# A change to a kernel

A Trainium2 kernel in raw Bass. Each change is traced through the code before it is run; then its result is given, and at the end why.

## The inputs

From the reference program:

~~~python
kernel_name = 'mk_lm_tower_d1_tok_ids1024_r4_835627'
~~~

The reference program's inputs, by name, type and shape:

~~~text
x: int32 [4, 512]
L0_tok_weight: float32 [256, 50257]
L0_tok_bias: float32 [256]
L0_attn_Wq: float32 [256, 128]
L0_attn_Wk: float32 [256, 128]
L0_attn_Wv: float32 [256, 256]
L0_attn_Wgk1: float32 [256, 16]
L0_attn_Wgk2: float32 [16, 128]
L0_attn_bgk2: float32 [128]
L0_attn_Wg: float32 [256, 256]
L0_attn_gnw: float32 [16]
L0_attn_Wo: float32 [256, 256]
L0_ffn_wq: float32 [256, 256]
L0_ffn_wk: float32 [256, 256]
L0_ffn_wv: float32 [256, 256]
L0_ffn_wo: float32 [256, 256]
L0_ffn_w_router: float32 [256, 8]
L0_ffn_wg: float32 [8, 256, 704]
L0_ffn_wu: float32 [8, 256, 704]
L0_ffn_wd: float32 [8, 704, 256]
L0_ffn_g1: float32 [256]
L0_ffn_g2: float32 [256]
~~~

## The kernel

This version passes the check below. Parts that the changes do not touch are left out, as marked.

~~~python
from contextlib import ExitStack
import numpy as np
import concourse.bass as bass
from concourse import mybir
ALU = mybir.AluOpType
ACT = mybir.ActivationFunctionType
AX = mybir.AxisListType
F32 = mybir.dt.float32
F16 = mybir.dt.float16
I32 = mybir.dt.int32
P = 128
B, T, D = 4, 512, 256
KC = D // P
TT = T // P
NT = B * TT
H = 16
DK, DV = 8, 16
HPG, G = 4, 4
LOW = 16
SUB = 64
HD = 16
UH, U = 8, B * H // 8
VW = UH * (HD + 1) + 32 - (HD + 1)
ST = 64
X, HID, TOP = 8, 704, 2
HC = [(c * P, min(P, HID - c * P)) for c in range(-(-HID // P))]
XT = (NT * P * TOP + X * (P - 1)) // P
ROWS = XT * P
W_SCALE = 256.0
DC, DQ = 2, len(HC) // 2
NEVER = -60000.0
def shape_constants():
    i = np.arange(P)
    inv = 1.0 / 10000.0 ** (np.arange(0, HD, 2, dtype=np.float32) / HD)
    ang = np.einsum("i,j->ij", np.arange(T, dtype=np.float32), inv)
    cos = np.cos(np.concatenate([ang, ang], -1)).astype(np.float32)
    sin = np.sin(np.concatenate([ang, ang], -1)).astype(np.float32)
    sin[:, :HD // 2] *= -1
    tile = lambda a: np.ascontiguousarray(a.reshape(TT, P, HD).transpose(1, 0, 2).reshape(P, -1))
    gate = np.ones(T, np.float32)
    gate[::SUB] = 0
    rows = H * DK
    e_reset = np.ones((X, NT), np.float32)
    e_reset[:, 0] = 0
    f = lambda a: np.ascontiguousarray(a, np.float32)
    parts = [
        ("ident", f(np.eye(P))),
        ("upto", f(i[:, None] <= i[None, :])),
        ("before", f(i[:, None] < i[None, :])),
        ("ones", f(np.ones((P, P)))),
        ("cos", tile(cos)), ("sin", tile(sin)),
        ("powers", f(np.broadcast_to(np.float32(-0.5), (P, TT * H)))),
        ("rank8", f(np.broadcast_to(X - np.arange(X), (P, X)))),
        ("ereset", f(np.broadcast_to(e_reset.reshape(-1), (P, X * NT)))),
        ("xreset", f(np.broadcast_to(np.float32([0] + [1] * (X - 1)), (P, X)))),
        ("eps", f(np.full((P, 1), 1e-5))), ("eps6", f(np.full((P, 1), 1e-6))), ("eps11", f(np.full((P, 1), 1e-11))),
        ("count", f(np.broadcast_to(i, (P, P)))),
        ("token", f(i[:, None] + P * np.arange(NT)[None, :])),
    ]
    heads = i // DV
    first = [
        ("subreset", f(np.broadcast_to(gate, (P, T)))),
        ("headblock", f(np.arange(rows)[:, None] // DK == np.arange(H * DV)[None, :] // DV)),
        ("headmean", f((heads[:, None] == heads[None, :]) / DV)),
        ("headmask", f((np.arange(rows)[:, None] // DK) % HPG == np.arange(HPG)[None, :])),
    ]
    half = [
        ("ident16", np.eye(P)),
        ("future_k", np.where(i[None, :] > i[:, None], NEVER, 0)),
        ("future_q", np.where(i[:, None] > i[None, :], NEVER, 0)),
    ]
    return packed(parts), packed(first), packed([(n, a.astype(np.float16)) for n, a in half])
def packed(parts):
    at, where = 0, {}
    for name, a in parts:
        where[name] = (at, a.shape[1])
        at += a.shape[1]
    return np.ascontiguousarray(np.concatenate([a for _, a in parts], 1)), where
UNROLL = True
CONST, CONST_FIRST, CONST_HALF = shape_constants()
class Arena:
    def __init__(self, tensor, words):
        self.tensor, self.words, self.at = tensor, words, 0
    def take(self, *shape, dtype=F32):
        n = int(np.prod(shape))
        words = n if dtype != F16 else n // 2
        assert self.at + words <= self.words, (self.at, words, self.words)
        ap = self.tensor[:, self.at:self.at + words]
        self.at += words
        if dtype != F32:
            ap = ap.bitcast(dtype)
        if len(shape) > 1:
            names = "abcd"[:len(shape)]
            ap = ap.rearrange(f"p ({' '.join(names)}) -> p {' '.join(names)}",
                              **{k: v for k, v in zip(names, shape)})
        return ap
def spread(ap, axis, n):
    ap = ap.unsqueeze(axis)
    shape = list(ap.shape)
    shape[axis] = n
    return ap.broadcast_to(shape)
def nds(t):
    return bass.ds(t, 1)
def repeat(eng, n, body):
    if UNROLL:
        for i in range(n):
            body(i)
    else:
        with eng.Fori(0, n) as i:
            body(i)
class Order:
    def __init__(self, eng, sem, base=0):
        self.eng, self.sem, self.base, self.n = eng, sem, base, 0
    def after(self, ins):
        self.n += 1
        ins.then_inc(self.sem, 1)
        self.eng.wait_ge(self.sem, self.base + self.n)
def linear_attention(nc, ctx, s):
    ar = Arena(s.scratch, s.scratch_words)
# ... lines 120 to 152 left out
    sem = {n: ctx.enter_context(nc.semaphore("gla_" + n)) for n in names}
    block = ctx.enter_context(nc.Block())
    @block.gpsimd
    def _(eng):
        eng.wait_ge(s.ids_in, 16)
        for t in range(NT):
            nc.gpsimd.indirect_dma_start(
                out=s.h[:, t, :], out_offset=None, in_=s.table,
                in_offset=bass.IndirectOffsetOnAxis(ap=s.ids[:, t:t + 1], axis=0),
            ).then_inc(s.rows_in[t // TT], 16)
        eng.wait_ge(s.const_in, 48)
        o = Order(eng, sem["pool"])
        for b in range(B):
            eng.wait_ge(sem["mv"], b + 1)
            if b:
                eng.wait_ge(sem["xn"], b * TT)
            o.after(eng.tensor_scalar(rstd, mv[:, :, 1], 1e-5, None, ALU.add))
            eng.tensor_tensor(rstd, rstd, c("powers")[:, 0:TT], ALU.pow).then_inc(sem["rstd"], 1)
    @block.scalar
    def _(eng):
        eng.wait_ge(s.const_in, 48)
        o = Order(eng, sem["act"])
        def x_and_low_rank(b):
            for k in range(KC):
                eng.wait_ge(sem["xTp"], b * KC + k + 1)
                eng.activation(xT[:, k, :], ps[:, k, :], ACT.Copy).then_inc(sem["xT"], 1)
            eng.wait_ge(sem["z1p"], b + 1)
            eng.activation(z1T[0:LOW, :], ps[0:LOW, 6, :], ACT.Copy).then_inc(sem["z1"], 1)
        def decays(b):
            eng.wait_ge(sem["zb"], b + 1)
            o.after(eng.activation(e1, zb, ACT.Abs))
            o.after(eng.activation(e1, e1, ACT.Exp, scale=-1.0))
            eng.activation(e1, e1, ACT.Ln, bias=1.0).then_inc(sem["lsig"], 1)
            for t in range(TT):
                eng.wait_ge(sem["vp"], b * 2 + t // 2 + 1)
                eng.activation(v_of(t), ps[:, t // 2, t % 2 * D:(t % 2 + 1) * D].rearrange(
                    "p (a j d) -> p a j d", j=2, d=DV), ACT.Copy).then_inc(sem["v"], 1)
            eng.wait_ge(sem["ls"], b + 1)
            eng.activation(e_in, ls, ACT.Exp, scale=1.0 / 16).then_inc(sem["exps"], 1)
            eng.activation(e_inv, ls, ACT.Exp, scale=-1.0 / 16).then_inc(sem["exps"], 1)
            eng.wait_ge(sem["dout"], b + 1)
            eng.activation(e_out, e_out, ACT.Exp, scale=1.0 / 16).then_inc(sem["exps"], 1)
            eng.wait_ge(sem["ksTp"], b + 1)
            eng.activation(ksT, ps[:, 0, :].rearrange("p (t n) -> p t n", t=TT), ACT.Copy).then_inc(sem["ksT"], 1)
            for k in range(KC):
                eng.wait_ge(sem["gp"], b * KC + k + 1)
                if k:
                    eng.wait_ge(sem["sg"], b * KC + k)
                else:
                    eng.wait_ge(sem["kst"], b + 1)
                eng.activation(th, ps[:, 6 + k, :], ACT.Tanh, scale=0.5).then_inc(sem["th"], 1)
        def one_over_rms(b):
            for k in range(KC):
                eng.wait_ge(sem["msp"], b * KC + k + 1)
                eng.activation(ogT[:, k, :], ps[:, 2 + k, :], ACT.Ln, bias=c("eps")).then_inc(sem["ln"], 1)
            for k in range(KC):
                eng.wait_ge(sem["ln"], b * KC + k + 1)
                eng.activation(ogT[:, k, :], ogT[:, k, :], ACT.Exp, scale=-0.5).then_inc(sem["rinv"], 1)
        x_and_low_rank(0)
        for b in range(B):
            decays(b)
            for k in range(KC):
                eng.wait_ge(sem["oT"], b + 1)
                if b:
                    eng.wait_ge(sem["yp"], b * 2)
                eng.activation(ogT[:, k, :], oT(k), ACT.Square).then_inc(sem["sq"], 1)
            if b + 1 < B:
                x_and_low_rank(b + 1)
            one_over_rms(b)
# ... lines 222 to 224 left out
        def transposes(b):
            for k in range(KC):
                for t in range(TT):
                    if k == 0:
                        eng.wait_ge(sem["xn"], b * TT + t + 1)
                    m = eng.transpose(ps[:, k, t * P:(t + 1) * P], xn[:, t, k * P:(k + 1) * P], c("ident"))
                m.then_inc(sem["xTp"], 1)
        def project(bank, w, n, name):
            for k in range(KC):
                m = eng.matmul(ps[0:n, bank, :], w[:, k, :], xT[:, k, :], start=k == 0, stop=k == KC - 1)
            m.then_inc(sem[name], 1)
        def gate_projections(b):
            eng.wait_ge(s.gla_w_in, s.gla_w_n)
            eng.wait_ge(sem["xT"], (b + 1) * KC)
            project(6, s.wgk1, LOW, "z1p")
# ... lines 240 to 299 left out
        def mean_squares(b):
            for k in range(KC):
                eng.wait_ge(sem["sq"], b * KC + k + 1)
                eng.matmul(ps[:, 2 + k, :], c("headmean"), ogT[:, k, :], start=True, stop=True)\
                   .then_inc(sem["msp"], 1)
# ... lines 305 to 326 left out
    def _(eng):
# ... lines 328 to 332 left out
        def moments(b):
# ... lines 334 to 336 left out
            for t in range(TT):
                eng.bn_stats(stats[:, t, :], s.h[:, b * TT + t, :]).then_inc(sem["dve"], 1)
            o.n += TT
            eng.wait_ge(sem["dve"], o.n)
            for t in range(TT):
                m = eng.bn_aggr(mv[:, t, :], stats[:, t, :])
                if t < TT - 1:
                    m.then_inc(sem["dve"], 1)
            o.n += TT - 1
            eng.wait_ge(sem["dve"], o.n)
            m.then_inc(sem["mv"], 1)
        def layernorm(b):
# ... lines 349 to 352 left out
            for t in range(TT):
                eng.tensor_scalar(xn[:, t, :], s.h[:, b * TT + t, :], mv[:, t, 0:1], rstd[:, t:t + 1],
                                  ALU.subtract, ALU.mult).then_inc(sem["xn"], 1)
        def gate_bias(b):
            eng.wait_ge(sem["gkp"], b + 1)
            eng.tensor_scalar(zb, ps[:, 7, :], s.bgk2, None, ALU.add).then_inc(sem["zb"], 1)
        def queries_and_keys(b):
# ... lines 360 to 365 left out
            eng.tensor_tensor(e_out.rearrange("p (a n) -> p a n", n=SUB),
                              ls_s[:, :, SUB - 1:SUB].broadcast_to([P, T // SUB, SUB]), ls_s,
                              ALU.subtract).then_inc(sem["dout"], 1)
            ei, ev, eo = (x.rearrange("p (t n) -> p t n", n=P) for x in (e_in, e_inv, e_out))
            eng.wait_ge(sem["exps"], b * 3 + 2)
# ... lines 371 to 393 left out
        def gate(b):
            for k in range(KC):
                eng.wait_ge(sem["th"], b * KC + k + 1)
                eng.scalar_tensor_tensor(sg[:, k, :], th, 1.0, ps[:, 6 + k, :], ALU.add, ALU.mult)\
                   .then_inc(sem["sg"], 1)
                eng.wait_ge(sem["sg"], b * KC + k + 1)
        def chunks(b):
            for t in range(TT):
                for g in range(G):
# ... lines 403 to 408 left out
                    if g == 1 and t < TT - 1:
# ... lines 410 to 417 left out
                        eng.wait_ge(sem["sadd"], b * (TT - 1) + t + 1)
                if b + 1 < B and t == 1:
                    moments(b + 1)
                if b + 1 < B and t == 2:
                    layernorm(b + 1)
        def normalise(b):
            for k in range(KC):
                eng.wait_ge(sem["rinv"], b * KC + k + 1)
                o.after(eng.scalar_tensor_tensor(ogT[:, k, :], oT(k), s.gnw_half, ogT[:, k, :], ALU.mult, ALU.mult))
                eng.tensor_tensor(ogT[:, k, :], ogT[:, k, :], sg[:, k, :], ALU.mult).then_inc(sem["og"], 1)
        def add_outputs(b):
            for i in range(2):
                eng.wait_ge(sem["yp"], b * 2 + i + 1)
                hh = s.h[:, b * TT + 2 * i:b * TT + 2 * i + 2, :]
                eng.tensor_tensor(hh, hh, ps[:, 4 + i, :].rearrange("p (t d) -> p t d", t=2),
                                  ALU.add).then_inc(sem["h"], 1)
# ... lines 434 to 446 left out
def softmax_attention(nc, ctx, s):
    ar = Arena(s.scratch, s.scratch_words)
# ... lines 449 to 467 left out
    junk = ar.take(D)
    stage = ar.take(2, HID)
    ps, c = s.psum, s.const
    OUT, TAIL, MAXB, STK = 3, 4, 5, 7
    at = {0: 0, 1: 4, 3: 7, 2: 8}
    names = ["mv", "rn", "n1", "n1Tp", "n1T", "pj", "va", "qkr", "rope", "hi", "stk", "sTp", "stT", "mp", "mx",
             "neg", "s2Tp", "q2T", "pp", "exp", "pv", "oq", "oqTp", "on", "oTp", "oT", "yp", "x", "g", "ssq", "r2",
             "n2", "nTp", "nT", "lp", "lg", "split", "w0", "w1", "dve", "act", "pool"]
    sem = {n: ctx.enter_context(nc.semaphore("att_" + n)) for n in names}
    block = ctx.enter_context(nc.Block())
    has_next = lambda u: u + 1 < U
    new_sequence = lambda u: u >= 0 and u % 2 == 0 and u // 2 + 1 < B
    closing = lambda u: u >= 2 and u % 2 == 0
    routing_turn = lambda u: u >= 3 and u % 2
    @block.gpsimd
    def _(eng):
        o = Order(eng, sem["pool"])
        def split(n):
            eng.wait_ge(sem[f"w{n % 2}"], 16 * (n // 2 + 1))
            w, w16 = stage[:, n % 2, :], (s.wg, s.wu)[n % 2]
            o.after(eng.tensor_scalar(w, w, W_SCALE, None, ALU.mult))
            o.after(eng.tensor_copy(w16[:, n // 2, 0, :], w))
            eng.tensor_tensor(w16[:, n // 2, 1, :], w, w16[:, n // 2, 0, :], ALU.subtract).then_inc(sem["split"], 1)
        def norm_factors(b):
            eng.wait_ge(sem["mv"], b + 1)
            eng.tensor_scalar(rn[:, b, 0, :], mv[:, b, :, 1], 1e-5, None, ALU.add).then_inc(sem["pool"], 1)
            eng.tensor_scalar(rn[:, b, 1, :], mv[:, b, :, 1], 1.0 + 1e-6, 1e-11, ALU.mult, ALU.add)\
               .then_inc(sem["pool"], 1)
            o.n += 2
            eng.wait_ge(sem["pool"], o.n)
            r = rn[:, b].rearrange("p a t -> p (a t)")
            eng.tensor_tensor(r, r, c("powers")[:, 0:2 * TT], ALU.pow).then_inc(sem["rn"], 1)
        def rms_factors(b):
            eng.wait_ge(sem["ssq"], (b + 1) * TT)
            o.after(eng.tensor_scalar(r2, ssq, 1.0 / D, 1e-6, ALU.mult, ALU.add))
            eng.tensor_tensor(r2, r2, c("powers")[:, 0:TT], ALU.pow).then_inc(sem["r2"], 1)
        chunks = iter(range(2 * X * KC))
        def splits(n):
            for _ in range(n):
                split(next(chunks))
        norm_factors(0)
        for u in range(-1, U):
            splits(1 if u in (-1, U - 1) else 2)
            if new_sequence(u):
                norm_factors(u // 2 + 1)
            splits(1 if u in (-1, U - 1) else 2)
            if closing(u):
                rms_factors(u // 2 - 1)
        rms_factors(B - 1)
    @block.sync
    def _(eng):
        def store_tokens(b):
            eng.wait_ge(sem["n2"], (b + 1) * TT)
            eng.dma_start(s.tokens[b * TT * P:(b + 1) * TT * P, :].rearrange("(t p) d -> p t d", p=P),
                          s.n2[:, b * TT:(b + 1) * TT, :]).then_inc(s.tokens_out, 16)
        for n in range(2 * X * KC):
            if n >= 2:
                eng.wait_ge(sem["split"], n - 1)
            eng.dma_start(stage[:, n % 2, :], s.wgu_dram[n % 2][n // 2]).then_inc(sem[f"w{n % 2}"], 16)
            if n in (18, 26):
                store_tokens((n - 18) // 8)
        for b in range(2, B):
            store_tokens(b)
    @block.scalar
    def _(eng):
        o = Order(eng, sem["act"])
        def n1_out(b, k):
            eng.wait_ge(sem["n1Tp"], b * KC + k + 1)
            eng.activation(n1T[:, k, :], ps[:, STK, :], ACT.Copy).then_inc(sem["n1T"], 1)
        def v_and_high(u, t):
            n = u * TT + t
            eng.wait_ge(sem["qkr"], n + 1)
            if u >= 2:
                eng.wait_ge(sem["pv"], (u - 1) * UH)
            hv = lambda a: a.rearrange("p (h d) -> p h d", d=HD)
            eng.activation(vh[:, u % 2, t, :, 0:HD], hv(ps[:, MAXB + t % 2, 2 * UH * HD:3 * UH * HD]), ACT.Copy)\
               .then_inc(sem["va"], 1)
            eng.wait_ge(sem["rope"], n + 1)
            if u:
                eng.wait_ge(sem["s2Tp"], u * 2)
            two = lambda a: a.rearrange("p h (j d) -> p h j d", d=HD)
            q, k = hv(qk[:, t % 2, 0:UH * HD]), hv(qk[:, t % 2, UH * HD:2 * UH * HD])
            eng.activation(two(sq[:, t, :, 0:2 * HD]), spread(q, 2, 2), ACT.Copy, scale=HD ** -0.5)\
               .then_inc(sem["hi"], 1)
            eng.activation(two(sk[:, t, :, 0:3 * HD])[:, :, 0:3:2, :], spread(k, 2, 2), ACT.Copy)\
               .then_inc(sem["hi"], 1)
        def stacks_out(u, t):
            eng.wait_ge(sem["sTp"], u * TT + t + 1)
            both = ps[:, STK, :].bitcast(F16).rearrange("p (s a n) -> p s a n", s=2, n=P)
            for i, dst in enumerate((qT, kT)):
                eng.activation(dst[:, u % 2, :, t * P:(t + 1) * P], both[:, i], ACT.Copy).then_inc(sem["stT"], 1)
        def shifted_q_out(u, ts):
            for t in ts:
                eng.wait_ge(sem["s2Tp"], u * 2 + t // 2 + 1)
                two = ps[:, (TAIL, STK)[t // 2], :].bitcast(F16).rearrange("p (s a n) -> p s a n", s=2, n=P)
                eng.activation(qT[:, u % 2, :, t * P:(t + 1) * P], two[:, t % 2], ACT.Copy).then_inc(sem["q2T"], 1)
        def exponentials(u, h):
            n = u * UH + h
            eng.wait_ge(sem["pp"], n + 1)
            if n >= 2:
                eng.wait_ge(sem["pv"], n - 1)
            src = ps[:, 0:3, :].rearrange("p a n -> p (a n)")[:, 0:10 * P]
            eng.activation(pT[:, n % 2, :], src, ACT.Exp).then_inc(sem["exp"], 1)
        def quad_out(quad):
            eng.wait_ge(sem["pv"], 4 * (quad + 1))
            if quad:
                eng.wait_ge(sem["oqTp"], quad)
            eng.activation(oq, ps[:, OUT, :], ACT.Copy).then_inc(sem["oq"], 1)
        def tail_out(name, b, k):
            eng.wait_ge(sem[name + "p"], b * KC + k + 1)
            if name == "oT" and b:
                eng.wait_ge(sem["lp"], b)
            if name == "nT":
                eng.wait_ge(sem["yp"], (b + 1) * 2)
            eng.activation(oT[:, k, :], ps[:, TAIL, :], ACT.Copy).then_inc(sem[name], 1)
        def squares(b):
            eng.wait_ge(sem["g"], (b + 1) * 2)
            for t in range(TT):
                eng.activation(junk, x[:, t, :], ACT.Square, accum_out=ssq[:, t:t + 1]).then_inc(sem["ssq"], 1)
                eng.wait_ge(sem["ssq"], b * TT + t + 1)
        def turn(u):
            def step(h):
                if u >= 0:
                    exponentials(u, h)
# ... lines 592 to 644 left out
    def _(eng):
# ... lines 646 to 730 left out
                eng.wait_ge(sem["on"], quad)
# ... lines 732 to 735 left out
            eng.wait_ge(sem["on"], 4 * (b + 1))
# ... lines 737 to 748 left out
        def n2_up(b, k):
            eng.wait_ge(sem["n2"], (b + 1) * TT)
            if k:
                eng.wait_ge(sem["nT"], b * KC + k)
            for t in range(TT):
                m = eng.transpose(ps[:, TAIL, t * P:(t + 1) * P], s.n2[:, b * TT + t, k * P:(k + 1) * P], c("ident"))
            m.then_inc(sem["nTp"], 1)
        def router(b):
            eng.wait_ge(sem["nT"], (b + 1) * KC)
# ... lines 758 to 764 left out
            def step(h):
                if u >= 0:
                    if h < UH - 1:
                        scores(u, h + 1)
                    weighted_values(u, h)
# ... lines 770 to 790 left out
                eng.wait_ge(sem["on"], 2 * u)
# ... lines 792 to 813 left out
                eng.wait_ge(sem["on"], 2 * u + 1)
                output_projection(u // 2 - 1, 1)
            if routing_turn(u):
                eng.wait_ge(sem["on"], 2 * u + 1)
# ... lines 818 to 831 left out
                    eng.wait_ge(sem["on"], 2 * u + 1)
# ... lines 833 to 856 left out
    def _(eng):
# ... lines 858 to 861 left out
        def moments(b):
            for t in range(TT):
                eng.bn_stats(stats[:, t, :], s.h[:, b * TT + t, :]).then_inc(sem["dve"], 1)
            o.n += TT
            eng.wait_ge(sem["dve"], o.n)
            for t in range(TT):
                m = eng.bn_aggr(mv[:, b, t, :], stats[:, t, :])
                if t < TT - 1:
                    m.then_inc(sem["dve"], 1)
            o.n += TT - 1
            m.then_inc(sem["mv"], 1)
            eng.wait_ge(sem["mv"], b + 1)
            eng.wait_ge(sem["dve"], o.n)
        def normalised(b, factor, out, done):
            for t in range(TT):
                eng.tensor_scalar(out[:, t, :], s.h[:, b * TT + t, :], mv[:, b, t, 0:1], rn[:, b, factor, t:t + 1],
                                  ALU.subtract, ALU.mult).then_inc(sem[done], 1)
        def rmsnormed(b):
            eng.wait_ge(sem["rn"], b + 1)
            normalised(b, 1, s.n2[:, b * TT:(b + 1) * TT, :], "n1")
        def rotate(u, t):
            n = u * TT + t
            eng.wait_ge(sem["pj"], n + 1)
            if n >= 2:
                eng.wait_ge(sem["hi"], 2 * (n - 1))
            qkp = v3(ps[:, MAXB + t % 2, 0:2 * UH * HD])
            cos, sin = (c(name)[:, t * HD:(t + 1) * HD] for name in ("cos", "sin"))
# ... lines 889 to 896 left out
        def low_halves(u, t):
            n = u * TT + t
            eng.wait_ge(sem["hi"], 2 * n + 2)
            o.after(eng.memset(sq[:, t, :, 3 * HD:3 * HD + 1], 0.0))
            o.after(eng.scalar_tensor_tensor(sq[:, t, :, 2 * HD:3 * HD], v3(qk[:, t % 2, 0:UH * HD]), HD ** -0.5,
                                             sq[:, t, :, 0:HD], ALU.mult, ALU.subtract))
            eng.tensor_tensor(sk[:, t, :, HD:2 * HD], v3(qk[:, t % 2, UH * HD:2 * UH * HD]), sk[:, t, :, 0:HD],
                              ALU.subtract).then_inc(sem["stk"], 1)
            eng.wait_ge(sem["stk"], n + 1)
        def maxima(u, t, hs):
# ... lines 907 to 925 left out
            eng.tensor_tensor(hq, out[:, :, :, 0:HD], spread(rden, 3, HD), ALU.mult).then_inc(sem["on"], 1)
            eng.wait_ge(sem["on"], quad + 1)
        def layernormed(b):
            eng.wait_ge(sem["ssq"], b * TT)
            normalised(b, 0, x, "x")
# ... lines 931 to 937 left out
        def n2_and_h(b):
# ... lines 939 to 941 left out
            for t in range(TT):
                eng.scalar_tensor_tensor(s.n2[:, b * TT + t, :], x[:, t, :], r2[:, t:t + 1], s.g2,
                                         ALU.mult, ALU.mult).then_inc(sem["n2"], 1)
            eng.wait_ge(sem["n2"], (b + 1) * TT)
        def logits(b):
            eng.wait_ge(sem["lp"], b + 1)
            eng.tensor_copy(s.logits[:, b * TT:(b + 1) * TT, :],
                            ps[:, TAIL, 0:TT * X].rearrange("p (t x) -> p t x", t=TT)).then_inc(sem["lg"], 1)
# ... lines 950 to 983 left out
            if has_next(u):
                maxima(u + 1, 3, range(UH // 2))
            if routing_turn(u):
                logits((u - 3) // 2)
            if has_next(u):
                maxima(u + 1, 3, range(UH // 2, UH))
        moments(0)
        for k in range(KC):
            m = eng.tensor_scalar(s.wqkv[:, k, :], s.wqkv[:, k, :], s.g1[:, k:k + 1], None, ALU.mult)
            if k < KC - 1:
                o.after(m)
        m.then_inc(s.att_w_in, 1)
        o.after(eng.memset(sq[:, :, :, 3 * HD:ST], 0.0))
        o.after(eng.memset(sk[:, :, :, 3 * HD:ST], 0.0))
        o.after(eng.memset(sk[:, :, :, 3 * HD:3 * HD + 1], 1.0))
        for u in range(2):
            o.after(eng.memset(va[:, u, :, UH * (HD + 1):VW], 0.0))
            o.after(eng.memset(vh[:, u, :, :, HD:HD + 1], 1.0))
        rmsnormed(0)
        for u in range(-1, U):
            turn(u)
        divided(2 * U - 1)
        layernormed(B - 1)
        for i in range(2):
            add_attention(B - 1, i)
        n2_and_h(B - 1)
        logits(B - 1)
def routing(nc, ctx, s):
    ar = Arena(s.scratch, s.scratch_words)
    ar.at = s.wd_words
    stage = ar.take(DQ, DC, D)
    tx = lambda: ar.take(NT, X)
    eq, one1, one2, lg2, both, pref, tot = (tx() for _ in range(7))
    m1, m2, pick, w1s, w2s = (ar.take(NT) for _ in range(5))
    incl, excl, tot_e = ar.take(X, NT), ar.take(X, NT), ar.take(X, NT)
    n_t, end_t = ar.take(X), ar.take(X)
    free = Arena(s.wqkv[:, :, :].rearrange("p k n -> p (k n)"), KC * 3 * D)
    slot, col, row = ar.take(TOP, NT), ar.take(TOP, NT), ar.take(TOP, NT)
    col_i = ar.tensor[:, ar.at:ar.at + TOP * NT].bitcast(I32).rearrange("p (i t) -> p i t", i=TOP)
    ar.at += TOP * NT
    in_row = ar.take(TOP * NT, P, dtype=F16)
    in_tile = free.take(TOP * NT, XT, dtype=F16)
    cmp_t, own = free.take(XT, X), free.take(XT)
    tiles_i = ar.tensor[:, ar.at:ar.at + X].bitcast(I32)
    ps, c = s.psum, s.const
    names = ["both", "cnt", "in", "src", "e", "we", "dve", "pad", "wd0", "wd1", "wd2", "hi", "lo"]
    sem = {n: ctx.enter_context(nc.semaphore("route_" + n)) for n in names}
    block = ctx.enter_context(nc.Block())
    @block.vector
    def _(eng):
        o = Order(eng, sem["dve"])
        eng.memset(stage[HC[-1][1]:P, DQ - 1, DC - 1, :], 0.0).then_inc(sem["pad"], 1)
        def first_of_the_largest(values, top, onehot):
            o.after(eng.tensor_reduce(top, values, AX.X, ALU.max))
            o.after(eng.tensor_tensor(eq, values, spread(top, 2, X), ALU.is_equal))
            o.after(eng.tensor_tensor(eq, eq, spread(c("rank8"), 1, NT), ALU.mult))
            o.after(eng.tensor_reduce(pick, eq, AX.X, ALU.max))
            o.after(eng.tensor_tensor(onehot, eq, spread(pick, 2, X), ALU.is_equal))
        lg = s.logits[:, :, :]
        first_of_the_largest(lg, m1, one1)
        o.after(eng.scalar_tensor_tensor(lg2, one1, -3e38, lg, ALU.mult, ALU.add))
        first_of_the_largest(lg2, m2, one2)
        eng.tensor_tensor(both, one1, one2, ALU.add).then_inc(sem["both"], 1)
        eng.tensor_tensor(w2s, m2, m1, ALU.subtract).then_inc(sem["e"], 1)
        eng.wait_ge(sem["we"], 1)
        o.after(eng.tensor_scalar(w1s, w2s, 1.0, None, ALU.add))
        o.after(eng.reciprocal(s.w[:, 0, :], w1s))
        o.after(eng.tensor_tensor(s.w[:, 1, :], w2s, s.w[:, 0, :], ALU.mult))
        eng.wait_ge(sem["cnt"], 1)
        o.after(eng.tensor_copy(pref, ps[:, 0, 0:NT * X].rearrange("p (t e) -> p t e", e=X)))
        o.after(eng.tensor_copy(tot_e, ps[:, 1, 0:NT * X].rearrange("p (t e) -> p e t", e=X)))
        o.after(eng.tensor_tensor_scan(incl.rearrange("p e t -> p (e t)"), c("ereset"),
                                       tot_e.rearrange("p e t -> p (e t)"), 0.0, ALU.mult, ALU.add))
        o.after(eng.tensor_tensor(excl, incl, tot_e, ALU.subtract))
        o.after(eng.tensor_scalar(tiles_i, incl[:, :, NT - 1], P - 1.0, None, ALU.add))
        o.after(eng.tensor_scalar(tiles_i, tiles_i, 7, None, ALU.arith_shift_right))
        o.after(eng.tensor_copy(n_t, tiles_i))
        o.after(eng.tensor_tensor_scan(end_t, c("ones")[:, 0:X], n_t, 0.0, ALU.mult, ALU.add))
        o.after(eng.tensor_tensor(cmp_t, spread(end_t, 1, XT), spread(c("count")[:, 0:XT], 2, X), ALU.is_le))
        o.after(eng.tensor_reduce(own, cmp_t, AX.X, ALU.add))
        o.after(eng.tensor_scalar(s.expert[:, :], own, X - 1.0, None, ALU.min))
        o.after(eng.tensor_tensor(n_t, end_t, n_t, ALU.subtract))
        o.after(eng.tensor_scalar(n_t, n_t, float(P), None, ALU.mult))
        o.after(eng.tensor_tensor(excl, excl, spread(n_t, 2, NT), ALU.add))
        o.after(eng.tensor_tensor(pref, pref, excl.rearrange("p e t -> p t e"), ALU.add))
        for i, onehot in enumerate((one1, one2)):
            o.after(eng.tensor_tensor(lg2, onehot, pref, ALU.mult))
            o.after(eng.tensor_reduce(slot[:, i, :], lg2, AX.X, ALU.add))
        o.after(eng.tensor_copy(s.slots[:, :, :], slot))
        o.after(eng.tensor_scalar(col_i, s.slots[:, :, :], 7, None, ALU.arith_shift_right))
        o.after(eng.tensor_copy(col, col_i))
        o.after(eng.scalar_tensor_tensor(row, col, -float(P), slot, ALU.mult, ALU.add))
        flat = lambda a: a.rearrange("p i t -> p (i t)")
        o.after(eng.tensor_tensor(in_tile, spread(c("count")[:, 0:XT], 1, TOP * NT), spread(flat(col), 2, XT),
                                  ALU.is_equal))
        for i in range(TOP):
            part = slice(i * NT, (i + 1) * NT)
            o.after(eng.tensor_tensor(in_tile[:, part], in_tile[:, part], spread(c("token"), 2, XT), ALU.mult))
        for n in range(0, TOP * NT, 8):
            m = eng.tensor_tensor(in_row[:, n:n + 8, :], spread(c("count"), 1, 8), spread(flat(row)[:, n:n + 8], 2, P),
                                  ALU.is_equal)
            m.then_inc(sem["in"], 1)
        eng.wait_ge(sem["src"], 1)
        o.after(eng.tensor_copy(s.source[:, :], ps[:, 2, 0:XT]))
        for n in range(X * DQ):
            eng.wait_ge(sem["hi"], n + 1)
            eng.scalar_tensor_tensor(s.wd[:, n * DC:(n + 1) * DC, 1, :], stage[:, n % DQ, :, :], W_SCALE,
                                     s.wd[:, n * DC:(n + 1) * DC, 0, :], ALU.mult, ALU.subtract).then_inc(sem["lo"], 1)
    @block.scalar
    def _(eng):
        eng.wait_ge(sem["e"], 1)
        eng.activation(w2s, w2s, ACT.Exp).then_inc(sem["we"], 1)
        for n in range(X * DQ):
            eng.wait_ge(sem[f"wd{n % DQ}"], 16 * DC * (n // DQ + 1))
            eng.activation(s.wd[:, n * DC:(n + 1) * DC, 0, :], stage[:, n % DQ, :, :], ACT.Copy, scale=W_SCALE)\
               .then_inc(sem["hi"], 1)
    @block.tensor
    def _(eng):
        eng.wait_ge(sem["both"], 1)
        rhs = both.rearrange("p t e -> p (t e)")
        eng.matmul(ps[:, 0, 0:NT * X], c("before"), rhs, start=True, stop=True)
        eng.matmul(ps[:, 1, 0:NT * X], c("ones"), rhs, start=True, stop=True).then_inc(sem["cnt"], 1)
        last = TOP * NT - 1
        for n in range(last + 1):
            if n % 8 == 0:
                eng.wait_ge(sem["in"], n // 8 + 1)
            m = eng.matmul(ps[:, 2, 0:XT], in_row[:, n, :], in_tile[:, n, :], start=n == 0, stop=n == last)
        m.then_inc(sem["src"], 1)
    @block.sync
    def _(eng):
        eng.wait_ge(sem["pad"], 1)
        for n in range(X * DQ):
            x, q = divmod(n, DQ)
            if n >= DQ:
                eng.wait_ge(sem["lo"], n - DQ + 1)
            for i in range(DC):
                h0, size = HC[q * DC + i]
                eng.dma_start(stage[0:size, q, i, :], s.wd_dram[x, h0:h0 + size, :]).then_inc(sem[f"wd{q}"], 16)
def experts(nc, ctx, s):
    ar = Arena(s.scratch, s.scratch_words)
    ar.at = s.wd_words
    xin = ar.take(2, D)
    hid = ar.take(2, HID)
    y = ar.take(2, D)
    xT = ar.take(2, 2, KC, P, dtype=F16)
    hT = ar.take(2, len(HC), P, dtype=F16)
    HH = HID // 2
    PRODUCTS = ((0, 0), (0, 1), (1, 0))
    ps, c = s.psum, s.const
    names = ["x0", "x1", "xTp", "xTh", "xT", "gp", "sil", "hid", "hTp", "hTh", "lo4", "hT", "yp", "y", "out0", "out1"]
    sem = {n: ctx.enter_context(nc.semaphore("exp_" + n)) for n in names}
    block = ctx.enter_context(nc.Block())
    rows = lambda dram, j: dram[bass.ds(j * P, P), :]
    def turns(tile, eng):
        for j in range(3):
            tile(j, j % 2, (j + 1) // 2 + 1, first=j == 0)
        pairs = (XT - 5) // 2
        with eng.Fori(0, pairs) as i:
            tile(2 * i + 3, 1, i + 3)
            tile(2 * i + 4, 0, i + 3)
        for j in range(2 * pairs + 3, XT):
            tile(j, j % 2, (j + 1) // 2 + 1, last=j == XT - 1)
    @block.sync
    def _(eng):
        def tile(j, r, nth, first=False, last=False):
            eng.wait_ge(sem["y"], j + 1)
            eng.dma_start(rows(s.results, j), y[:, r, :]).then_inc(sem[f"out{r}"], 16)
        turns(tile, eng)
        for r in range(2):
            eng.wait_ge(sem[f"out{r}"], 16 * ((XT + 1 - r) // 2))
    @block.gpsimd
    def _(eng):
        eng.wait_ge(s.tokens_out, 16 * B)
        for j in range(XT):
            if j >= 2:
                eng.wait_ge(sem["xTp"], j - 1)
            eng.indirect_dma_start(out=xin[:, j % 2, :], out_offset=None, in_=s.tokens,
                                   in_offset=bass.IndirectOffsetOnAxis(ap=s.source[:, j:j + 1], axis=0))\
               .then_inc(sem[f"x{j % 2}"], 16)
    @block.tensor
    def _(eng):
        def load(r, nth):
            eng.wait_ge(sem[f"x{r}"], 16 * nth)
            for k in range(KC):
                m = eng.transpose(ps[:, 6, k * P:(k + 1) * P], xin[:, r, k * P:(k + 1) * P], c("ident"))
            m.then_inc(sem["xTp"], 1)
        def down(j, e, first=False):
            eng.wait_ge(sem["hT"], j + 1)
            if not first:
                eng.wait_ge(sem["y"], j)
            n = 0
            for q, (_, size) in enumerate(HC):
                for a, b in PRODUCTS:
                    n += 1
                    m = eng.matmul(ps[:, 7, 0:D], hT[0:size, a, q, :],
                                   s.wd[0:size, bass.ds(e * len(HC) + q, 1), b, :].rearrange("p a n -> p (a n)"),
                                   start=n == 1, stop=n == 3 * len(HC))
            m.then_inc(sem["yp"], 1)
        def expert(j):
            return eng.value_load(s.expert[0:1, bass.ds(j, 1)], min_val=0, max_val=X - 1)
        def tile(j, r, nth, first=False, last=False):
            e = expert(j)
            if first:
                load(0, 1)
            eng.wait_ge(sem["xT"], j + 1)
            for u in range(2):
                if not first:
                    eng.wait_ge(sem["hid"], 2 * j - 1 + u)
                for which, w in enumerate((s.wg, s.wu)):
                    n = 0
                    for k in range(KC):
                        for a, b in PRODUCTS:
                            n += 1
                            m = eng.matmul(ps[:, 2 * u + which, 0:HH], xT[:, r, a, k, :],
                                           w[:, bass.ds(e * KC + k, 1), b, u * HH:(u + 1) * HH]
                                           .rearrange("p a n -> p (a n)"), start=n == 1, stop=n == 3 * KC)
                m.then_inc(sem["gp"], 1)
            if not last:
                load(1 - r, nth)
            if not first:
                down(j - 1, expert(j - 1), first=isinstance(j, int) and j == 1)
            eng.wait_ge(sem["hid"], 2 * j + 2)
            for q, (h0, n) in enumerate(HC):
                m = eng.transpose(ps[0:n, 4 + q // 4, (q % 4) * P:(q % 4 + 1) * P], hid[:, r, h0:h0 + n], c("ident"))
            m.then_inc(sem["hTp"], 1)
            if last:
                down(j, e)
        turns(tile, eng)
    full = HID // P
    rest = HC[-1][1]
    chunk = lambda n: ps[:, 4:6, :].rearrange("p a (q n) -> p (a q) n", n=P)[:, 0:n, :]
    @block.scalar
    def _(eng):
        def x_high(j, r):
            eng.wait_ge(sem["xTp"], j + 1)
            eng.activation(xT[:, r, 0, :, :], ps[:, 6, 0:D].rearrange("p (k n) -> p k n", k=KC), ACT.Copy)\
               .then_inc(sem["xTh"], 1)
        def tile(j, r, nth, first=False, last=False):
            if first:
                x_high(0, 0)
            for u in range(2):
                eng.wait_ge(sem["gp"], 2 * j + u + 1)
                eng.activation(hid[:, r, u * HH:(u + 1) * HH], ps[:, 2 * u, 0:HH], ACT.Silu, scale=1 / W_SCALE)\
                   .then_inc(sem["sil"], 1)
            if not last:
                x_high(j + 1, 1 - r)
            eng.wait_ge(sem["hTp"], j + 1)
            if not first:
                eng.wait_ge(sem["yp"], j)
            eng.activation(hT[:, 0, 0:full, :], chunk(full), ACT.Copy).then_inc(sem["hTh"], 1)
            eng.activation(hT[0:rest, 0, full, :], chunk(full + 1)[0:rest, full, :], ACT.Copy).then_inc(sem["hTh"], 1)
        turns(tile, eng)
    @block.vector
    def _(eng):
        def x_low(j, r):
            eng.wait_ge(sem["xTh"], j + 1)
            eng.tensor_tensor(xT[:, r, 1, :, :], ps[:, 6, 0:D].rearrange("p (k n) -> p k n", k=KC), xT[:, r, 0, :, :],
                              ALU.subtract).then_inc(sem["xT"], 1)
        def result(j, r, stored):
            eng.wait_ge(sem["yp"], j + 1)
            if not isinstance(stored, int) or stored > 0:
                eng.wait_ge(sem[f"out{r}"], 16 * stored)
            eng.tensor_scalar(y[:, r, :], ps[:, 7, 0:D], 1 / W_SCALE, None, ALU.mult).then_inc(sem["y"], 1)
        def tile(j, r, nth, first=False, last=False):
            if first:
                x_low(0, 0)
            for u in range(2):
                eng.wait_ge(sem["sil"], 2 * j + u + 1)
                half = hid[:, r, u * HH:(u + 1) * HH]
                eng.scalar_tensor_tensor(half, ps[:, 2 * u + 1, 0:HH], 1 / W_SCALE, half, ALU.mult, ALU.mult)\
                   .then_inc(sem["hid"], 1)
            if not last:
                x_low(j + 1, 1 - r)
            if not first:
                result(j - 1, 1 - r, nth - 2)
            eng.wait_ge(sem["hTh"], 2 * j + 2)
            eng.tensor_tensor(hT[:, 1, 0:full, :], chunk(full), hT[:, 0, 0:full, :], ALU.subtract)\
               .then_inc(sem["lo4"], 1)
            eng.tensor_tensor(hT[0:rest, 1, full, :], chunk(full + 1)[0:rest, full, :], hT[0:rest, 0, full, :],
                              ALU.subtract).then_inc(sem["hT"], 1)
            if last:
                result(j, r, j // 2)
        turns(tile, eng)
def combine(nc, ctx, s, out):
    ar = Arena(s.scratch, s.scratch_words)
    got = ar.take(NT * TOP, D)
    names = ["y"]
    sem = {n: ctx.enter_context(nc.semaphore("comb_" + n)) for n in names}
    back = [ctx.enter_context(nc.semaphore(f"comb_back{i}")) for i in range(NT)]
    done = ctx.enter_context(nc.semaphore("comb_done"))
    block = ctx.enter_context(nc.Block())
    out_t = out.rearrange("(t p) d -> p t d", p=P)
    @block.gpsimd
    def _(eng):
        for t in range(NT):
            for i in range(TOP):
                eng.indirect_dma_start(
                    out=got[:, t * TOP + i, :], out_offset=None, in_=s.results,
                    in_offset=bass.IndirectOffsetOnAxis(ap=s.slots[:, i, t:t + 1], axis=0)).then_inc(back[t], 16)
    @block.vector
    def _(eng):
        for t in range(NT):
            eng.wait_ge(back[t], 16 * TOP)
            for i in range(TOP):
                m = eng.scalar_tensor_tensor(s.h[:, t, :], got[:, t * TOP + i, :], s.w[:, i, t:t + 1], s.h[:, t, :],
                                             ALU.mult, ALU.add)
                m.then_inc(sem["y"], 1)
                eng.wait_ge(sem["y"], t * TOP + i + 1)
    @block.sync
    def _(eng):
        for t in range(0, NT, 2):
            eng.wait_ge(sem["y"], (t + 2) * TOP)
            eng.dma_start(out_t[:, t:t + 2, :], s.h[:, t:t + 2, :]).then_inc(done, 16)
        eng.wait_ge(done, 16 * NT // 2)
class Shared:
    pass
def build(nc, a, out):
    s = Shared()
    with ExitStack() as ctx:
        sb = lambda name, shape, dt=F32: ctx.enter_context(nc.sbuf_tensor(name, shape, dt))
        sem = lambda name: ctx.enter_context(nc.semaphore(name))
        s.psum = ctx.enter_context(nc.psum_tensor("psum", [P, 8, 512], F32))
        s.h = sb("h", [P, NT, D])
        s.scratch_words = 17536
        s.scratch = sb("scratch", [P, s.scratch_words])
        tables = {}
        def table_views(tile, packed_tables):
            for name, (at, n) in packed_tables[1].items():
                tables[name] = tile[:, at:at + n]
        const = sb("const", [P, CONST[0].shape[1]])
        const_half = sb("const_half", [P, CONST_HALF[0].shape[1]], F16)
        table_views(const, CONST)
        table_views(const_half, CONST_HALF)
        s.const = lambda name: tables[name]
        s.ids = sb("ids", [P, NT], I32)
        s.table = a["table"]
        s.n2 = sb("n2", [P, NT, D])
        w3 = lambda name, n: sb(name, [P, KC, n])
        early = Arena(s.n2[:, :, :].rearrange("p t d -> p (t d)"), NT * D)
        s.gwq, s.gwk, s.wgk1, s.wvg, s.gwo = (early.take(KC, n) for n in (P, P, LOW, 2 * D, D))
        s.wgk2 = early.take(P)
        s.wg, s.wu = (sb(n, [P, X * KC, 2, HID], F16) for n in ("w_gate", "w_up"))
        s.wd_words = X * len(HC) * D
        s.wd = s.scratch[:, 0:s.wd_words].bitcast(F16).rearrange("p (q a n) -> p q a n", a=2, n=D)
        s.wgu_dram = [a[n].rearrange("x (k p) n -> (x k) p n", p=P) for n in ("wg", "wu")]
        s.wd_dram = a["wd"]
        s.tokens = nc.dram_tensor("tokens", [NT * P, D], F32).ap()
        s.source = sb("source", [P, XT], I32)
        s.results = nc.dram_tensor("results", [ROWS, D], F32).ap()
        s.slots, s.expert = sb("slots", [P, TOP, NT], I32), sb("expert", [P, XT], I32)
        w_choice = sb("w_choice", [P, TOP, NT]); s.w = w_choice[:, :, :]
        s.tokens_out = sem("tokens_out")
        s.tok_bias = early.take(D)
        const_first = early.take(CONST_FIRST[0].shape[1])
        table_views(const_first, CONST_FIRST)
        s.bgk2_t = sb("bgk2", [P, 1]); s.bgk2 = s.bgk2_t[:, :]
        s.gnw_t = sb("gnw", [P, 1]); s.gnw_half = s.gnw_t[:, :]
        s.ids_in, s.const_in, s.gla_w_in, s.vec_in = sem("ids_in"), sem("const_in"), sem("gla_w_in"), sem("vec_in")
        s.rows_in = [sem(f"rows_in{b}") for b in range(B)]
        s.gla_w_n, s.vec_n = 16 * 7, 16 * 3 + 1
        s.logits = sb("logits", [P, NT, X])
        s.wqkv, s.wo, s.wr = w3("wqkv", 3 * D), w3("wo", D), w3("wr", X)
        s.g1_t = sb("g1", [P, KC]); s.g1 = s.g1_t[:, :]
        s.g2_t = sb("g2", [P, D]); s.g2 = s.g2_t[:, :]
        s.ident16, s.future_k, s.future_q = (tables[n] for n in ("ident16", "future_k", "future_q"))
        s.att_w_in = sem("att_w_in")
        s.att_w_n = 16 * 7 + 1
        block = nc.Block()
        with block:
            @block.sync
            def _(eng):
                eng.dma_start(s.ids[:, :], a["ids"]).then_inc(s.ids_in, 16)
                for tile, name in ((const[:, :], "const"), (const_first, "const_first"), (const_half[:, :], "const_half")):
                    eng.dma_start(tile, a[name]).then_inc(s.const_in, 16)
                eng.dma_start(s.tok_bias, a["tok_bias"].partition_broadcast(P)).then_inc(s.vec_in, 16)
                kc = lambda name: a[name].rearrange("(k p) n -> p k n", p=P)
                eng.dma_start(s.gwq[:, :, :], kc("Wq")).then_inc(s.gla_w_in, 16)
                eng.dma_start(s.gwk[:, :, :], kc("Wk")).then_inc(s.gla_w_in, 16)
                eng.dma_start(s.wgk1[:, :, :], kc("Wgk1")).then_inc(s.gla_w_in, 16)
                eng.dma_start(s.wgk2[0:LOW, :], a["Wgk2"]).then_inc(s.gla_w_in, 16)
                eng.dma_start(s.wvg[:, :, 0:D], kc("Wv")).then_inc(s.gla_w_in, 16)
                eng.dma_start(s.wvg[:, :, D:2 * D], kc("Wg")).then_inc(s.gla_w_in, 16)
                eng.dma_start(s.gwo[:, :, :], kc("Wo")).then_inc(s.gla_w_in, 16)
                for i, name in enumerate(("wq", "wk", "wv")):
                    eng.dma_start(s.wqkv[:, :, i * D:(i + 1) * D], kc(name)).then_inc(s.att_w_in, 16)
                eng.dma_start(s.wo[:, :, :], kc("wo")).then_inc(s.att_w_in, 16)
                eng.dma_start(s.wr[:, :, :], kc("w_router")).then_inc(s.att_w_in, 16)
                eng.dma_start(s.g1, a["g1"]).then_inc(s.att_w_in, 16)
                eng.dma_start(s.g2, a["g2"].partition_broadcast(P)).then_inc(s.att_w_in, 16)
                eng.dma_start(s.bgk2, a["bgk2"]).then_inc(s.vec_in, 16)
                eng.dma_start(s.gnw_half, a["gnw"]).then_inc(s.vec_in, 16)
            @block.vector
            def _(eng):
                eng.wait_ge(s.vec_in, 48)
                eng.tensor_scalar(s.gnw_half, s.gnw_half, 0.5, None, ALU.mult).then_inc(s.vec_in, 1)
        with ExitStack() as stage:
            linear_attention(nc, stage, s)
        with ExitStack() as stage:
            softmax_attention(nc, stage, s)
        with ExitStack() as stage:
            routing(nc, stage, s)
        with ExitStack() as stage:
            experts(nc, stage, s)
        with ExitStack() as stage:
            combine(nc, stage, s, out)
def kernel(**inputs):
    import concourse.bacc as bacc
    from concourse.bass_utils import run_bass_kernel_spmd as run
    src = {
        "ids": inputs["x"].reshape(NT, P).T,
        "table": inputs["L0_tok_weight"].T,
# ... lines 1395 to 1399 left out
    for n in ("Wq", "Wk", "Wv", "Wgk1", "Wgk2", "bgk2", "Wg", "gnw", "Wo"):
        src[n] = inputs["L0_attn_" + n]
    for n in ("wq", "wk", "wv", "wo", "w_router", "g1", "g2", "wg", "wu", "wd"):
        src[n] = inputs["L0_ffn_" + n]
    src["g1"] = src["g1"].reshape(KC, P).T
    src["gnw"] = np.tile(src["gnw"], P // DV).reshape(P, 1)
    src["bgk2"] = src["bgk2"].reshape(P, 1)
    nc = bacc.Bacc("TRN2", target_bir_lowering=False, num_devices=1)
    arrays, aps = {}, {}
    for name, v in src.items():
        v = np.ascontiguousarray(v)
        arrays["in_" + name] = v
        aps[name] = nc.dram_tensor("in_" + name, list(v.shape), mybir.dt.from_np(v.dtype), kind="ExternalInput").ap()
    out = nc.dram_tensor("out_y", [NT * P, D], F32, kind="ExternalOutput").ap()
# ... lines 1414 to 1417 left out
~~~

## The check

Each version is built for the chip and then run in the instruction-level simulator with its race detector on. The run must end, and the outputs must be finite and agree with the reference within bounds. A version can fail by a data race, a semaphore race, a deadlock, NaN or inf, wrong values, a read of memory that it has not written, or a refusal by the build. The simulator fills memory that was never written with NaN and refuses most reads of bytes that still belong to an earlier tile.

## Change 1, to the kernel above

~~~diff
--- before.py
+++ after.py
@@ -27,6 +27,7 @@
 XT = (NT * P * TOP + X * (P - 1)) // P
 ROWS = XT * P
 W_SCALE = 256.0
+STAGES = 6
 DC, DQ = 2, len(HC) // 2
 NEVER = -60000.0
 def shape_constants():
@@ -526,8 +527,13 @@
             eng.dma_start(stage[:, n % 2, :], s.wgu_dram[n % 2][n // 2]).then_inc(sem[f"w{n % 2}"], 16)
             if n in (18, 26):
                 store_tokens((n - 18) // 8)
-        for b in range(2, B):
-            store_tokens(b)
+        store_tokens(2)
+        for b in range(3):
+            eng.wait_ge(s.tokens_out, 16 * (b + 1))
+            eng.wait_ge(sem["nTp"], (b + 1) * KC)
+            for n in (2 * b, 2 * b + 1):
+                s.load_down(eng, n)
+        store_tokens(3)
     @block.scalar
     def _(eng):
         o = Order(eng, sem["act"])
@@ -1011,7 +1017,6 @@
 def routing(nc, ctx, s):
     ar = Arena(s.scratch, s.scratch_words)
     ar.at = s.wd_words
-    stage = ar.take(DQ, DC, D)
     tx = lambda: ar.take(NT, X)
     eq, one1, one2, lg2, both, pref, tot = (tx() for _ in range(7))
     m1, m2, pick, w1s, w2s = (ar.take(NT) for _ in range(5))
@@ -1026,13 +1031,23 @@
     cmp_t, own = free.take(XT, X), free.take(XT)
     tiles_i = ar.tensor[:, ar.at:ar.at + X].bitcast(I32)
     ps, c = s.psum, s.const
-    names = ["both", "cnt", "in", "src", "e", "we", "dve", "pad", "wd0", "wd1", "wd2", "hi", "lo"]
+    names = ["both", "cnt", "in", "src", "e", "we", "dve", "pad", "scaled", "hi", "lo_dve", "lo_pool"]
     sem = {n: ctx.enter_context(nc.semaphore("route_" + n)) for n in names}
     block = ctx.enter_context(nc.Block())
     @block.vector
     def _(eng):
         o = Order(eng, sem["dve"])
-        eng.memset(stage[HC[-1][1]:P, DQ - 1, DC - 1, :], 0.0).then_inc(sem["pad"], 1)
+        eng.wait_ge(s.tokens_out, 16 * 3)
+        for n in range(DQ - 1, STAGES, DQ):
+            eng.memset(s.stage[HC[-1][1]:P, n, DC - 1, :], 0.0).then_inc(sem["pad"], 1)
+        thirds = iter(range(DQ - 1, X * DQ, DQ))
+        def low_parts(k):
+            for _ in range(k):
+                n = next(thirds)
+                eng.wait_ge(sem["hi"], n + 1)
+                eng.scalar_tensor_tensor(s.wd[:, n * DC:(n + 1) * DC, 1, :], s.stage[:, n % STAGES], W_SCALE,
+                                         s.wd[:, n * DC:(n + 1) * DC, 0, :], ALU.mult, ALU.subtract)\
+                   .then_inc(sem["lo_dve"], 1)
         def first_of_the_largest(values, top, onehot):
             o.after(eng.tensor_reduce(top, values, AX.X, ALU.max))
             o.after(eng.tensor_tensor(eq, values, spread(top, 2, X), ALU.is_equal))
@@ -1045,6 +1060,7 @@
         first_of_the_largest(lg2, m2, one2)
         eng.tensor_tensor(both, one1, one2, ALU.add).then_inc(sem["both"], 1)
         eng.tensor_tensor(w2s, m2, m1, ALU.subtract).then_inc(sem["e"], 1)
+        low_parts(2)
         eng.wait_ge(sem["we"], 1)
         o.after(eng.tensor_scalar(w1s, w2s, 1.0, None, ALU.add))
         o.after(eng.reciprocal(s.w[:, 0, :], w1s))
@@ -1083,20 +1099,35 @@
             m = eng.tensor_tensor(in_row[:, n:n + 8, :], spread(c("count"), 1, 8), spread(flat(row)[:, n:n + 8], 2, P),
                                   ALU.is_equal)
             m.then_inc(sem["in"], 1)
+        low_parts(2)
         eng.wait_ge(sem["src"], 1)
         o.after(eng.tensor_copy(s.source[:, :], ps[:, 2, 0:XT]))
-        for n in range(X * DQ):
-            eng.wait_ge(sem["hi"], n + 1)
-            eng.scalar_tensor_tensor(s.wd[:, n * DC:(n + 1) * DC, 1, :], stage[:, n % DQ, :, :], W_SCALE,
-                                     s.wd[:, n * DC:(n + 1) * DC, 0, :], ALU.mult, ALU.subtract).then_inc(sem["lo"], 1)
+        low_parts(X - 4)
     @block.scalar
     def _(eng):
+        def high_parts(ns):
+            for n in ns:
+                eng.wait_ge(s.down_in[n % STAGES], 16 * DC * (n // STAGES + 1))
+                if n % DQ == DQ - 1 and n < STAGES:
+                    eng.wait_ge(sem["pad"], n // DQ + 1)
+                st, hi = s.stage[:, n % STAGES], s.wd[:, n * DC:(n + 1) * DC, 0, :]
+                if n % DQ < DQ - 1:
+                    eng.activation(st, st, ACT.Copy, scale=W_SCALE).then_inc(sem["scaled"], 1)
+                    eng.wait_ge(sem["scaled"], n // DQ * (DQ - 1) + n % DQ + 1)
+                    eng.activation(hi, st, ACT.Copy).then_inc(sem["hi"], 1)
+                else:
+                    eng.activation(hi, st, ACT.Copy, scale=W_SCALE).then_inc(sem["hi"], 1)
+        high_parts(range(4))
         eng.wait_ge(sem["e"], 1)
         eng.activation(w2s, w2s, ACT.Exp).then_inc(sem["we"], 1)
+        high_parts(range(4, X * DQ))
+    @block.gpsimd
+    def _(eng):
         for n in range(X * DQ):
-            eng.wait_ge(sem[f"wd{n % DQ}"], 16 * DC * (n // DQ + 1))
-            eng.activation(s.wd[:, n * DC:(n + 1) * DC, 0, :], stage[:, n % DQ, :, :], ACT.Copy, scale=W_SCALE)\
-               .then_inc(sem["hi"], 1)
+            if n % DQ < DQ - 1:
+                eng.wait_ge(sem["hi"], n + 1)
+                eng.tensor_tensor(s.wd[:, n * DC:(n + 1) * DC, 1, :], s.stage[:, n % STAGES],
+                                  s.wd[:, n * DC:(n + 1) * DC, 0, :], ALU.subtract).then_inc(sem["lo_pool"], 1)
     @block.tensor
     def _(eng):
         eng.wait_ge(sem["both"], 1)
@@ -1111,14 +1142,13 @@
         m.then_inc(sem["src"], 1)
     @block.sync
     def _(eng):
-        eng.wait_ge(sem["pad"], 1)
-        for n in range(X * DQ):
-            x, q = divmod(n, DQ)
-            if n >= DQ:
-                eng.wait_ge(sem["lo"], n - DQ + 1)
-            for i in range(DC):
-                h0, size = HC[q * DC + i]
-                eng.dma_start(stage[0:size, q, i, :], s.wd_dram[x, h0:h0 + size, :]).then_inc(sem[f"wd{q}"], 16)
+        for n in range(STAGES, X * DQ):
+            x, q = divmod(n - STAGES, DQ)
+            if q == DQ - 1:
+                eng.wait_ge(sem["lo_dve"], x + 1)
+            else:
+                eng.wait_ge(sem["lo_pool"], x * (DQ - 1) + q + 1)
+            s.load_down(eng, n)
 def experts(nc, ctx, s):
     ar = Arena(s.scratch, s.scratch_words)
     ar.at = s.wd_words
@@ -1326,7 +1356,15 @@
         s.wd_words = X * len(HC) * D
         s.wd = s.scratch[:, 0:s.wd_words].bitcast(F16).rearrange("p (q a n) -> p q a n", a=2, n=D)
         s.wgu_dram = [a[n].rearrange("x (k p) n -> (x k) p n", p=P) for n in ("wg", "wu")]
-        s.wd_dram = a["wd"]
+        s.stage = s.n2[:, 0:3 * TT, :].rearrange("p (n i) d -> p n i d", i=DC)
+        s.down_in = [sem(f"down_in{n}") for n in range(STAGES)]
+        def load_down(eng, n):
+            x, q = divmod(n, DQ)
+            for i in range(DC):
+                h0, size = HC[q * DC + i]
+                eng.dma_start(s.stage[0:size, n % STAGES, i, :], a["wd"][x, h0:h0 + size, :])\
+                   .then_inc(s.down_in[n % STAGES], 16)
+        s.load_down = load_down
         s.tokens = nc.dram_tensor("tokens", [NT * P, D], F32).ap()
         s.source = sb("source", [P, XT], I32)
         s.results = nc.dram_tensor("results", [ROWS, D], F32).ap()
~~~

### Trace

1. The diff, hunk by hunk.
 - `STAGES = 6` is added.
 - Attention sync: after the weight loop come `store_tokens(2)`, then three trips that wait on `s.tokens_out` and `nTp` and issue two `s.load_down` calls each, then `store_tokens(3)`.
 - Routing loses its scratch `stage` and the semaphores `wd0..2` and `lo`. It gains `scaled`, `lo_dve` and `lo_pool`.
 - Routing vector: two pad memsets into `s.stage`, and low parts of slices n%3==2 in groups of 2, 2 and 4.
 - Routing scalar: `high_parts`, with in-place scaling for n%3<2. Routing gpsimd: a new block for those low parts.
 - Routing sync: loads n=6..23 only.
 - Build: `s.stage` is a view of `s.n2[:, 0:12, :]`; six `down_in` semaphores; `load_down`.

2. Geometry. HID=704, so `HC` has 6 chunks, the last of 64 rows; DC=2, DQ=3, X*DQ=24. `s.n2` has 16 tiles of 256 words; its first 12 give 6 slots of 2 tiles. Slot n is tiles 2n and 2n+1, and batch b is tiles 4b..4b+3, which is slots 2b and 2b+1. Trip b loads exactly the slots of batch b, so the indices agree. `sem`, `s.n2` and `a` exist before `load_down` is defined.

3. Who still reads batch b of `s.n2` when `load_down` writes it? The readers are the store DMA and `n2_up`, which transposes `s.n2[:, b * TT + t, ...]`. `n2_up` increments `nTp` once per k, and its last value for batch b is 2b+2. `eng.wait_ge(sem["nTp"], (b + 1) * KC)` asks for 2, 4, 6. TensorE matmuls complete in program order, so that reader is closed. `n2_and_h` is partly left out.

4. The store as reader: does `wait_ge(s.tokens_out, 16 * (b + 1))` identify the store of batch b? Sync issues store 0 after n=18, store 1 after n=26 and store 2 just before the trips. Each does `.then_inc(s.tokens_out, 16)` on one semaphore. Between them sync waits only on `split` and `n2`, never on `tokens_out`. At the b=0 wait for 16, as much as 48 has therefore been issued.
 The Trainium skill on DMA says completion is not FIFO per issuing engine, that intermediate counts identify no bytes, and that two in-flight DMAs on one semaphore can fill each other's count. So 16 may be eight increments of store 0 and eight of store 1, or some of store 2. The b=1 wait for 32 has the same form.
 The b=2 wait for 48 is exact, because store 3 is issued only afterwards. Two of the three waits are ambiguous, and the loads behind them overwrite bytes that the stores may still read.

5. Does any other wait order store 0 before the b=0 trip? The weight-loop waits concern `w0`/`w1` staging through `split`. The stores wait for `n2`, which vector increments after writing. `nTp` comes from TensorE reading SBUF. None follows from a store's completion. In simulated time store 0 is probably long finished, but nothing establishes that order.

6. How did the earlier code wait on `tokens_out`? Only gpsimd in `experts` waited, for `16 * B`, the sum of all four stores, which only one set of increments can meet. The printed code keeps such DMA counts total or per slot: `rows_in` per batch, `comb_back` per tile, `x0`/`x1`, `out0`/`out1`. The partial waits here are new in kind.

7. Vector's `wait_ge(s.tokens_out, 48)` in routing: could store 3 help meet it? Sync passed its own exact 48 before issuing store 3, and the routing block follows the attention block. The count is already there; this wait is not the weak one.

8. `down_in`: each slot gets two DMAs, +32. Scalar waits `16 * DC * (n // STAGES + 1)`: 32 at n=0, 64 at n=6, 128 at n=23. The next load into a slot waits for the low part, which waited for `hi`, which followed the `down_in` wait. Every such wait is therefore a total.

9. Padding: n=2 and n=5 leave rows 64..127 of the second tile unloaded. The memsets cover `s.stage[64:128, n, 1, :]` for slots 2 and 5, and scalar waits for `pad` 1 and 2 there. Slices 8, 14, 20 reuse slot 2 and 11, 17, 23 reuse slot 5. Slices with q=2 are never scaled in place, so the zeros remain.

10. Values: for q<2, scalar writes 256*w over the slot, then its fp16 copy; `scaled` is waited at 1, 2, 3, 4 for n=0, 1, 3, 4, matching the increments. Gpsimd subtracts the copy from the scaled slot. For q=2, vector computes slot*256 minus the fp16 copy. Both give the low part. Gpsimd operands are all SBUF, shapes [128, 2, 256], and it waits `hi` n+1.

11. Can routing deadlock? Vector gives `both` and `e`, then needs `hi` 3 and 6. Scalar does n=0..3, sees `e`, runs Exp, and does 4 and 5. Load n=6 needs `lo_pool` 1, n=8 `lo_dve` 1, n=11 `lo_dve` 2. The second `low_parts(2)` takes n=8 and 11, releasing loads 14 and 17. The final four take 14, 17, 20, 23, with load 20 needing the fifth. The last load, n=23, needs `lo_dve` 6 from n=17. The counts close, and `we` is raised before scalar blocks on later loads.

12. In attention, the b=2 trip waits for `nTp` 6, from `n2_up(2)` on TensorE. Its caller is partly left out, but nothing printed there depends on store 3 or the down loads, so no cycle appears.

13. Weighing: routing counts, padding and arithmetic agree. The fault is in attention's sync loop, where waits for 16 and 32 on `tokens_out` can be met by increments of different unordered stores. It is met at b=0, on the wait itself, before the load behind it. A data race between store and load is the consequence. The forecast is that the detector objects to the semaphore first; the remaining doubt is whether it treats stores on one queue as ordered.

Verdict before the run: it fails with a semaphore race (chance of passing: 24 in 100).

### Result

The version passed the check.

## Why change 1 passed

A near version failed with a data race:

~~~text
RaceCondition: Single-core race (core 0)
WRITE(n2) without proper synchronization with prior op READ(n2) which is PE instruction #2429, but this WRITE is only synchronized with PE instructions through #2404. The current op is SDMA packets on HWDGE queue of SP (qSPDynamicHW) engines 0,1,2,3,4,5,6,7,8,9,10,11,12,13,14,15 (#64 on engine 0).
Prior Instruction I-5226 :  PE Matmult wait:S[att_n2]>=12 out=[dt.float32@psum_set+2048:[[4096, 128], [1, 128]]] in=[dt.float32@const_set:[[995, 128], [1, 128]], dt.float32@n2_set+2048:[[4096, 128], [1, 128]]] start_tensor_calc=True stop_tensor_calc=True is_transpose=True tile_size=(128, 128) tile_position=(0, 0) 
[cut]
~~~

From that version to this one:

~~~diff
--- before.py
+++ after.py
@@ -531,4 +531,5 @@
         for b in range(3):
             eng.wait_ge(s.tokens_out, 16 * (b + 1))
+            eng.wait_ge(sem["nTp"], (b + 1) * KC)
             for n in (2 * b, 2 * b + 1):
                 s.load_down(eng, n)
~~~

The easiest place to break is the attention sync loop: `s.load_down` overwrites tiles of `s.n2` that TensorE may still be transposing. Trip b=2 loads slots 4 and 5, which are tiles 8 to 11. `n2_up` for batch 2 reads those tiles and raises `nTp` once per k. `eng.wait_ge(sem["nTp"], (b + 1) * KC)` therefore asks for 6, which only the last transposes of batch 2 reach.

The near version lacks that line. Its message names a WRITE of n2 by the SP queue against PE instruction #2429, I-5226. That transpose waits `S[att_n2]>=12`, and counted in elements its offset 2048 is tile 8 (8 × 256), so it is `n2_up(2, 0)` at t=0. The write was ordered only through PE #2404.

The `tokens_out` wait covers another reader, the store. `n2` at 12 permits both store and transpose, so a finished store says nothing of TensorE.

The 16 and 32 counts are also sound. At n=31 sync waits for `split` 30, so weight load 29, issued after store 1, has landed on all 16 engines. By the Trainium skill on DMA, each engine's increment lands after its earlier writes.

On a chip. No chip run of this version is shown, and a pass in the simulator leaves that open.

The trace in hindsight. Step 5 went wrong: "None follows from a store's completion." It read `split` only as protection of the staging slot. Stores 0 and 1 follow loads 18 and 26, and loads 27 to 29 come behind them on the same queue. `split` reaches 30 only after `split(29)` has waited for `w1` at 240, which is exactly fifteen loads of 16. Store and weight load both span 128 partitions, so k=16 by the DMA page. Strong ordering per engine then puts `tokens_out` at 32 or more before the trips begin.

So step 4's "Two of the three waits are ambiguous" and step 13's data race are false: the 16 and 32 are met beforehand, and 48 is a total, as step 4 said. Step 4 applied the partial-count warning without the strongly ordered write described on the same page. Why the simulator accepts these waits is not shown by its message. Step 3 had the decisive `nTp` line right, and the counts of steps 8 to 11 hold on recount.

To carry over. When freed SBUF is reloaded by DMA, list every reader, the store and the TensorE transposes alike, and find a wait for each. Before calling a partial DMA count ambiguous, check whether a later, fully awaited DMA on the same queue and the same engines has already proved the earlier ones done.
